# A change to a kernel

A Trainium2 kernel in Tile for eight cores. Each change is traced through the code before it is run; then its result is given, and at the end why.

## The inputs

From the reference program:

~~~python
kernel_name = 'mk_recurrent_d2_jaxref_r8_0ba7a1'
~~~

The reference program's inputs, by name, type and shape, before any split over the cores:

~~~text
L0_attn_x: bfloat16 [4, 256, 512]
L0_attn_wq: bfloat16 [512, 512]
L0_attn_wk: bfloat16 [512, 512]
L0_attn_wv: bfloat16 [512, 512]
L0_attn_wo: bfloat16 [512, 512]
L0_ffn_gate_w: bfloat16 [8, 512]
L0_ffn_gate_b: bfloat16 [8]
L0_ffn_expert_w: bfloat16 [8, 512, 512]
L0_ffn_expert_b: bfloat16 [8, 512]
L1_attn_w_qkv: bfloat16 [768, 512]
L1_attn_b_qkv: bfloat16 [768]
L1_attn_w_dense: bfloat16 [512, 512]
L1_attn_b_dense: bfloat16 [512]
L1_ffn_router_w: bfloat16 [4, 512]
L1_ffn_A: bfloat16 [4, 16, 512]
L1_ffn_B: bfloat16 [4, 512, 16]
~~~

## The kernel

This version passes the check below. Lines that stand in the diff are not repeated here, as marked.

~~~python
import numpy as np
import ml_dtypes
import concourse.bass as bass
from concourse import mybir
from concourse.libnrt import (
    PhysicalAddress,
    get_dma_mask_from_physical,
    logical_to_physical_core_id,
)
F32 = mybir.dt.float32
BF = mybir.dt.bfloat16
H = mybir.dt.float16
U32 = mybir.dt.uint32
ALU = mybir.AluOpType
ACTF = mybir.ActivationFunctionType
AX = mybir.AxisListType
# ... lines 17 to 55 stand in the diff
    me = arm.logical
    rank = me % 8
    dst = me - rank + (rank ^ 1)
    ps, pd = _phys(arm, me), _phys(arm, dst)
    return PhysicalAddress.from_phys(pd), get_dma_mask_from_physical(ps, pd)
def _phys(arm, logical):
    return logical_to_physical_core_id(logical, arm.node_id_4, trn_type="TRN2")
def kernel(tc, ins, outs):
    nc = tc.nc
    v, s, g, te, sy = nc.vector, nc.scalar, nc.gpsimd, nc.tensor, nc.sync
    tab_np, cst_np = _tables()
    tab_d = nc.inline_tensor(tab_np, name="tab_d")
    cst_d = nc.inline_tensor(cst_np, name="cst_d")
# ... lines 69 to 249 stand in the diff
            te.transpose(psg[:, c, :], gw[:, c * 128 : (c + 1) * 128], cst[0:12, 0:12])
        v.tensor_copy(gT[:], psg[:])
        psl = psB.tile([128, 2, 8], F32, name="psb")
        for c in range(4):
# ... lines 254 to 260 stand in the diff
        v.tensor_tensor(lg[:], psl[:, 0, :], t8[:], op=ALU.subtract)
        v.scalar_tensor_tensor(lg[:], lg[:], rs0[:], gb[:], op0=ALU.mult, op1=ALU.add)
        def top(lg):
            m8 = wk.tile([128, 8], F32, name="m8")
            i8 = wk.tile([128, 8], U32, name="i8")
            f8 = wk.tile([128, 8], F32, name="f8")
            v.max(m8[:], lg)
            v.max_index(i8[:], m8[:], lg)
            v.tensor_copy(f8[:], i8[:])
            return m8, f8
# ... lines 271 to 381 stand in the diff
        v.tensor_tensor(df[:, 0:1], m8[:, 1:2], m8[:, 0:1], op=ALU.subtract)
        s.activation(df[:, 1:2], df[:, 0:1], ACTF.Exp)
        v.tensor_scalar(df[:, 2:3], df[:, 1:2], 1.0, None, op0=ALU.add)
        v.reciprocal(df[:, 3:4], df[:, 2:3])
        g4 = wk.tile([128, 2, 4], F32, name="g4")
        v.tensor_scalar(df[:, 2:3], df[:, 3:4], 4.0, None, op0=ALU.mult)
        v.tensor_scalar(g4[:, 0, :], iota8[:, 0:4], f8[:, 1:2], df[:, 1:2], op0=ALU.is_equal, op1=ALU.mult)
        v.scalar_tensor_tensor(g4[:, 1, :], iota8[:, 0:4], f8[:, 0:1], g4[:, 0, :], op0=ALU.is_equal, op1=ALU.add)
# ... lines 390 to 408 stand in the diff
~~~

## The check

Each version is built for the chip and then run in the instruction-level simulator with its race detector on. The run must end, and the outputs must be finite and agree with the reference within bounds. A version can fail by a data race, a semaphore race, a deadlock, NaN or inf, wrong values, a read of memory that it has not written, or a refusal by the build. The simulator fills memory that was never written with NaN and refuses most reads of bytes that still belong to an earlier tile. Tile gives a tile its slot at its first write; tiles of one tag take their slots in the order in which the code first writes them, while other ready work may be reordered; a deadlock over slots is found when the kernel is built. The race detector takes semaphore waits and drains, with what follows from them, as order. Queue order serves between TensorE's matmuls and transposes, except in the row-tile case below; on another engine it does not order a compute instruction's write after an earlier compute instruction's read, whatever the distance. It also counts as data races, when nothing orders them, two engines on one PSUM bank and 32-partition quadrant, reads included; two matmuls from different row tiles of one tiling mode into one bank and quadrant; and two Pool instructions in which different Q7 cores both read or both write the same 16 partitions, the cores being counted from each operand's start partition. A wait on an engine's compute instruction covers its earlier compute instructions. Most reads of SBUF or PSUM bytes last written under another tensor's name are refused, padding included.

## Change 1, to the kernel above

~~~diff
--- before.py
+++ after.py
@@ -17,39 +17,38 @@
 NEG = -1.0e30
 EPS = 1e-5
 def input_shard_spec():
-    return {"L0_attn_x": (("core_a", "core_b"), None, None)}
+    return {
+        "L0_attn_x": (("core_a", "core_b"), None, None),
+        "L0_attn_wq": ("hbm", None),
+        "L0_attn_wk": ("hbm", None),
+        "L0_attn_wv": ("hbm", None),
+        "L1_attn_w_qkv": ("hbm", None),
+        "L1_attn_b_qkv": ("hbm",),
+    }
 def _tables():
-    pos = np.arange(256)
-    th = pos.astype(np.float32)
+    p = np.arange(128)
+    th = np.arange(256).astype(np.float32)
     inv = (1.0 / np.float32(1e6) ** (np.arange(0, 16, 2, dtype=np.float32) / np.float32(16))).astype(np.float32)
     fr = (th[:, None] * inv[None, :]).astype(np.float32)
     emb = np.concatenate([fr, fr], -1)
     c1, s1 = np.cos(emb), np.sin(emb)
     s1 = np.concatenate([-s1[:, :8], s1[:, 8:]], -1)
     c0, s0 = np.cos(th), np.sin(th)
-    tab = np.zeros((8, 128, 48), np.float32)
-    p = np.arange(128)
-    for pid in range(8):
-        h = pid & 1
-        own = np.arange(128) + 128 * h
-        oth = np.arange(128) + 128 * (1 - h)
-        t = tab[pid]
-        t[:, 0], t[:, 1], t[:, 2] = c0[own], s0[own], -s0[own]
-        t[:, 3], t[:, 4], t[:, 5] = c0[oth], s0[oth], -s0[oth]
-        t[:, 6] = NEG if h == 0 else 0.0
-        even = ((p % 32) < 16).astype(np.float32)
-        t[:, 7], t[:, 8] = 0.25 * even, 0.25 * (1 - even)
-        t[:, 9], t[:, 10] = even / 16, (1 - even) / 16
-        t[:, 11] = -0.5
-        t[:, 16:32] = c1[own]
-        t[:, 32:48] = s1[own]
-    tab = tab.reshape(8 * 128, 48)
+    tab = np.zeros((128, 80), np.float32)
+    even = ((p % 32) < 16).astype(np.float32)
+    for b in range(2):
+        r = p + 128 * b
+        tab[:, 3 * b], tab[:, 3 * b + 1], tab[:, 3 * b + 2] = c0[r], s0[r], -s0[r]
+        tab[:, 16 + 16 * b : 32 + 16 * b] = c1[r]
+        tab[:, 48 + 16 * b : 64 + 16 * b] = s1[r]
+    tab[:, 6], tab[:, 7] = 0.25 * even, 0.25 * (1 - even)
+    tab[:, 8], tab[:, 9] = even / 16, (1 - even) / 16
     cst = np.zeros((128, 648), np.float32)
     cst[:, 0:128] = np.eye(128)
     cst[:, 128:256] = np.where(p[None, :] > p[:, None], NEG, 0)
     cst[:, 256:384] = np.where(p[:, None] > p[None, :], NEG, 0)
-    cst[0::32, 384:640] = -1
-    cst[1::32, 512:640] = 1
+    cst[0::32, 384:512] = -1
+    cst[1::32, 512:640] = -1
     cst[:, 640:648] = np.arange(8)[None, :]
     return tab, cst.astype(ml_dtypes.bfloat16)
 def _pair_target(arm):
@@ -69,181 +68,253 @@
     x = ins["L0_attn_x"]
     out = outs[0]
     groups = [list(range(8))]
-    pid = sy.partition_id()
-    half = pid % 2
+    ENG = mybir.EngineType
     with (
         tc.sbuf_pool(name="one", bufs=1) as one,
         tc.sbuf_pool(name="wk", bufs=2) as wk,
-        tc.psum_pool(name="psA", bufs=2) as psA,
-        tc.psum_pool(name="psB", bufs=3) as psB,
+        tc.psum_pool(name="psA", bufs=5) as psA,
+        tc.psum_pool(name="psB", bufs=1) as psB,
+        tc.psum_pool(name="psO", bufs=1) as psO,
         tc.psum_pool(name="psY", bufs=1) as psY,
     ):
         xt = [one.tile([128, 512], BF, name=f"x{b}") for b in range(2)]
-        sy.dma_start(out=xt[0][:], in_=x[0, bass.ds(half * 128, 128), :])
-        sy.dma_start(out=xt[1][:], in_=x[0, bass.ds(128 - half * 128, 128), :])
-        tab = one.tile([128, 48], F32, name="tab")
-        sy.dma_start(out=tab[:], in_=tab_d[bass.ds(pid * 128, 128), :])
+        sy.dma_start(out=xt[0][:], in_=x[0, 0:128, :])
+        s.dma_start(out=xt[1][:], in_=x[0, 128:256, :])
         cst = one.tile([128, 648], BF, name="cst")
         s.dma_start(out=cst[:], in_=cst_d[:, :])
+        tab = one.tile([128, 80], F32, name="tab")
+        s.dma_start(out=tab[:], in_=tab_d[:, :])
         def wT(name, src, rows):
             t = one.tile([128, 4, rows], BF, name=name)
             sy.dma_start_transpose(out=t[:], in_=src)
             return t
-        wkT = wT("wkT", ins["L0_attn_wk"][:, :], 512)
-        wqT = wT("wqT", ins["L0_attn_wq"][:, :], 512)
-        wvT = wT("wvT", ins["L0_attn_wv"][:, :], 512)
-        xTo = wT("xTo", xt[0][:], 128)
+        wkT = wT("wkT", ins["L0_attn_wk"][:, :], 256)
+        wqT = wT("wqT", ins["L0_attn_wq"][:, :], 256)
+        wvT = wT("wvT", ins["L0_attn_wv"][:, :], 256)
+        half = sy.partition_id() % 2
+        xo_ = one.tile([128, 512], BF, name="xown")
+        sy.dma_start(out=xo_[:], in_=x[0, bass.ds(half * 128, 128), :])
+        xTo = wT("xTo", xo_[:], 128)
         ewT = [wT(f"ewT{e}", ins["L0_ffn_expert_w"][e, :, :], 512) for e in range(8)]
         woT = wT("woT", ins["L0_attn_wo"][:, :], 512)
-        wqkvT = wT("wqkvT", ins["L1_attn_w_qkv"][:, :], 768)
+        wqkvT = wT("wqkvT", ins["L1_attn_w_qkv"][:, :], 384)
         aT = wT("aT", ins["L1_ffn_A"][:, :, :].flatten_outer_dims(), 64)
+        wdT = wT("wdT", ins["L1_attn_w_dense"][:, :], 512)
         gw = one.tile([12, 512], BF, name="gw")
-        g.dma_start(out=gw[0:8, :], in_=ins["L0_ffn_gate_w"][:, :])
-        g.dma_start(out=gw[8:12, :], in_=ins["L1_ffn_router_w"][:, :])
         gb = one.tile([128, 8], BF, name="gb")
-        g.dma_start(out=gb[:], in_=ins["L0_ffn_gate_b"][:].unsqueeze(0).to_broadcast([128, 8]))
         eb = one.tile([8, 512], BF, name="eb")
-        g.dma_start(out=eb[:], in_=ins["L0_ffn_expert_b"][:, :])
-        bq = one.tile([1, 768], BF, name="bq")
-        g.dma_start(out=bq[:], in_=ins["L1_attn_b_qkv"][:].unsqueeze(0))
+        bq = one.tile([1, 384], BF, name="bq")
         bd = one.tile([1, 512], BF, name="bd")
-        g.dma_start(out=bd[:], in_=ins["L1_attn_b_dense"][:].unsqueeze(0))
         bn = one.tile([128, 4, 4, 16], BF, name="bn")
+        s.dma_start(out=gw[0:8, :], in_=ins["L0_ffn_gate_w"][:, :])
+        s.dma_start(out=gw[8:12, :], in_=ins["L1_ffn_router_w"][:, :])
+        s.dma_start(out=gb[:], in_=ins["L0_ffn_gate_b"][:].unsqueeze(0).to_broadcast([128, 8]))
+        s.dma_start(out=eb[:], in_=ins["L0_ffn_expert_b"][:, :])
+        sy.dma_start(out=bq[:], in_=ins["L1_attn_b_qkv"][:].unsqueeze(0))
+        sy.dma_start(out=bd[:], in_=ins["L1_attn_b_dense"][:].unsqueeze(0))
         for e in range(4):
-            g.dma_start(out=bn[:, :, e, :], in_=ins["L1_ffn_B"][e, :, :].rearrange("(o p) r -> p o r", p=128))
-        wdn = one.tile([128, 4, 512], BF, name="wdn")
-        s.dma_start(out=wdn[:], in_=ins["L1_attn_w_dense"][:, :].rearrange("(o p) c -> p o c", p=128))
+            sy.dma_start(out=bn[:, :, e, :], in_=ins["L1_ffn_B"][e, :, :].rearrange("(o p) r -> p o r", p=128))
         idb = cst[:, 0:128]
         triS, triT = cst[:, 128:256], cst[:, 256:384]
-        sel = cst[:, 384:640].rearrange("p (b k) -> p b k", b=2)
+        sel = cst[:, 384:640].rearrange("p (e k) -> p e k", e=2)
         idh = one.tile([128, 128], H, name="idh")
         v.tensor_copy(idh[:], idb)
-        iota8 = one.tile([128, 8], F32, name="iota8")
-        v.tensor_copy(iota8[:], cst[:, 640:648])
-        onesb = one.tile([128, 128], BF, name="onesb")
-        v.memset(onesb[:], 1.0)
-        onesz = one.tile([128, 2, 32], BF, name="onesz")
-        v.memset(onesz[:], 0.0)
-        v.memset(onesz[:, 0, 0:16], 1.0)
-        v.memset(onesz[:, 1, 16:32], 1.0)
-        om = tab[:, 6:7]
-        mpads = []
-        for i in range(2):
-            t = one.tile([128, 2, 4, 32], BF, name=f"mpad{i}")
-            g.memset(t[:], 0.0)
-            v.tensor_copy(t[:, :, :, 1], om.unsqueeze(2).to_broadcast([128, 2, 4]))
-            mpads.append(t)
+        mhalf = one.tile([128, 1], F32, name="mhalf")
+        v.memset(mhalf[:], -0.5)
         def layernorm(src, name):
             st = wk.tile([128, 6], F32, name="st")
             mv = one.tile([128, 2], F32, name="mv" + name)
             v.bn_stats(st[:], src)
             v.bn_aggr(mv[:], st[:])
+            rs = one.tile([128, 1], F32, name="rs" + name)
             ve = wk.tile([128, 1], F32, name="ve")
-            rs = one.tile([128, 1], F32, name="rs" + name)
             v.tensor_scalar(ve[:], mv[:, 1:2], EPS, None, op0=ALU.add)
-            g.tensor_tensor(rs[:], ve[:], tab[:, 11:12], op=ALU.pow)
+            g.tensor_tensor(rs[:], ve[:], mhalf[:], op=ALU.pow)
+            return mv, rs
+        def normed(src, mv, rs, name):
             xn = one.tile([128, 512], H, name="xn" + name)
             v.tensor_scalar(xn[:], src, mv[:, 0:1], rs[:], op0=ALU.subtract, op1=ALU.mult)
-            return xn, mv, rs
-        def transpose4(dst, src, ident, dt, copy):
-            ps = psB.tile([128, 4, 128], dt, name="psb")
+            return xn
+        def transpose4(dst, src, copy):
+            ps = psA.tile([128, 4, 128], H, name="psa")
             for c in range(4):
-                te.transpose(ps[:, c, :], src[:, c * 128 : (c + 1) * 128], ident)
+                te.transpose(ps[:, c, :], src[:, c * 128 : (c + 1) * 128], idh[:])
             copy(dst, ps[:])
         def vcopy(d, a):
             v.tensor_copy(d, a)
         def scopy(d, a):
             s.activation(d, a, ACTF.Copy)
+        ms = tc.manual_schedule(engines={ENG.PE})
+        ms.__enter__()
         xnT = one.tile([128, 4, 2, 128], H, name="xnT")
-        ln = []
+        stats = [layernorm(xt[b][:], f"0{b}") for b in range(2)]
         for b in range(2):
-            r = layernorm(xt[b][:], f"0{b}")
-            ln.append(r)
-            transpose4(xnT[:, :, b, :], r[0][:], idh[:], H, scopy)
-        def proj(w, b, cols=512):
-            ps = psB.tile([128, 512], F32, name="psb")
-            for c in range(4):
-                te.matmul(ps[:], lhsT=xnT[:, c, b, :], rhs=w[:, c, :], start=c == 0, stop=c == 3)
+            xn = normed(xt[b][:], *stats[b], f"0{b}")
+            transpose4(xnT[:, :, b, :], xn[:], scopy)
+        iota8 = one.tile([128, 8], F32, name="iota8")
+        g.tensor_copy(iota8[:], cst[:, 640:648])
+        onesb = one.tile([128, 128], BF, name="onesb")
+        g.memset(onesb[:], 1.0)
+        mpad = one.tile([128, 2, 2, 4, 32], BF, name="mpad")
+        g.memset(mpad[:], 0.0)
+        va0 = one.tile([128, 2, 16, 17], H, name="va0")
+        g.memset(va0[:, :, :, 16:17], 1.0)
+        va1 = one.tile([128, 2, 4, 17], H, name="va1")
+        g.memset(va1[:, :, :, 16:17], 1.0)
+        def proj(w):
+            ps = psA.tile([128, 2, 256], F32, name="psa")
+            for b in range(2):
+                for c in range(4):
+                    te.matmul(ps[:, b, :], lhsT=xnT[:, c, b, :], rhs=w[:, c, :], start=c == 0, stop=c == 3, skip_group_check=True)
             return ps
-        def rope0(ps, b):
-            a = wk.tile([128, 256, 2], F32, name="ra")
-            o = wk.tile([128, 256, 2], H, name="ro")
-            pv = ps[:].rearrange("p (n t) -> p n t", t=2)
-            s.activation(a[:], pv, ACTF.Copy, scale=tab[:, 3 * b : 3 * b + 1])
-            v.scalar_tensor_tensor(o[:, :, 0], pv[:, :, 1], tab[:, 3 * b + 2 : 3 * b + 3], a[:, :, 0], op0=ALU.mult, op1=ALU.add)
-            v.scalar_tensor_tensor(o[:, :, 1], pv[:, :, 0], tab[:, 3 * b + 1 : 3 * b + 2], a[:, :, 1], op0=ALU.mult, op1=ALU.add)
-            return o[:].rearrange("p n t -> p (n t)")
-        kT = one.tile([128, 4, 2, 128], H, name="kT0")
-        qz = one.tile([128, 4, 2, 128], H, name="qz0")
-        def make_qz(dst, src, mcol):
-            ps = psB.tile([128, 4, 128], H, name="psb")
-            for c in range(4):
-                te.transpose(ps[:, c, :], src[:, c * 128 : (c + 1) * 128], idh[:])
-            v.tensor_scalar(dst[:, :, 0, :], ps[:], tab[:, mcol : mcol + 1], None, op0=ALU.mult)
-            s.activation(dst[:, :, 1, :], ps[:], ACTF.Copy, scale=tab[:, mcol + 1 : mcol + 2])
-        for b in range(2):
-            kr = rope0(proj(wkT, b), b)
-            transpose4(kT[:, :, b, :], kr, idh[:], H, vcopy)
-        qr = rope0(proj(wqT, 0), 0)
-        make_qz(qz, qr, 7)
-        vz = []
-        for b in range(2):
-            t = one.tile([128, 16, 2, 32], H, name=f"vz0{b}")
-            g.memset(t[:], 0.0)
-            ps = proj(wvT, b)
-            pv = ps[:].rearrange("p (n e d) -> p n e d", e=2, d=16)
-            s.activation(t[:, :, 0, 0:16], pv[:, :, 0, :], ACTF.Copy)
-            v.tensor_copy(t[:, :, 1, 16:32], pv[:, :, 1, :])
-            vz.append(t)
-        def attention(name, qz, kt_of, vz_of):
-            ctxT = one.tile([128, 4, 128], H, name="ctxT" + name)
-            for j in range(4):
-                mp = mpads[j % 2]
-                for h in range(2):
-                    pS = psA.tile([128, 2, 2, 2, 128], F32, name="psa")
-                    for gi in range(2):
-                        gg = 2 * h + gi
-                        r = slice(32 * gg, 32 * gg + 32)
-                        te.matmul(pS[:, gi, :, 0, :], lhsT=idb, rhs=triS.unsqueeze(1).to_broadcast([128, 2, 128]), start=True, stop=False, skip_group_check=True)
-                        for e in range(2):
-                            te.matmul(pS[:, gi, e, :, :], lhsT=qz[r, j, e, :], rhs=kt_of(j)[r, :, :], start=False, stop=True, skip_group_check=True)
-                    mx = wk.tile([128, 2, 2, 2], F32, name="mx")
-                    v.tensor_reduce(mx[:], pS[:], axis=AX.X, op=ALU.max)
-                    v.scalar_tensor_tensor(
-                        mp[:, :, 2 * h : 2 * h + 2, 0].rearrange("p e g -> p g e"),
-                        mx[:, :, :, 1], om, mx[:, :, :, 0], op0=ALU.add, op1=ALU.max)
+        def rope0(ps, name):
+            o = one.tile([128, 2, 128, 2], H, name=name)
+            for b in range(2):
+                a = wk.tile([128, 128, 2], F32, name="ra")
+                pv = ps[:, b, :].rearrange("p (n t) -> p n t", t=2)
+                s.activation(a[:], pv, ACTF.Copy, scale=tab[:, 3 * b : 3 * b + 1])
+                v.scalar_tensor_tensor(o[:, b, :, 0], pv[:, :, 1], tab[:, 3 * b + 2 : 3 * b + 3], a[:, :, 0], op0=ALU.mult, op1=ALU.add)
+                v.scalar_tensor_tensor(o[:, b, :, 1], pv[:, :, 0], tab[:, 3 * b + 1 : 3 * b + 2], a[:, :, 1], op0=ALU.mult, op1=ALU.add)
+            return o[:].rearrange("p b n t -> p b (n t)")
+        def make_kT(src, name):
+            ps = psA.tile([128, 2, 2, 128], H, name="psa")
+            for b in range(2):
+                for j in range(2):
+                    te.transpose(ps[:, j, b, :], src[:, b, j * 128 : (j + 1) * 128], idh[:])
+            kT = one.tile([128, 2, 2, 128], H, name=name)
+            scopy(kT[:], ps[:])
+            return kT
+        def make_qz(src, mcol, name):
+            ps = psA.tile([128, 2, 2, 128], H, name="psa")
+            for b in range(2):
+                for j in range(2):
+                    te.transpose(ps[:, j, b, :], src[:, b, j * 128 : (j + 1) * 128], idh[:])
+            qz = one.tile([128, 2, 2, 2, 128], H, name=name)
+            v.tensor_scalar(qz[:, :, 0, :, :], ps[:], tab[:, mcol : mcol + 1], None, op0=ALU.mult)
+            s.activation(qz[:, :, 1, :, :], ps[:], ACTF.Copy, scale=tab[:, mcol + 1 : mcol + 2])
+            return qz
+        psk = proj(wkT)
+        psq = proj(wqT)
+        kr = rope0(psk, "kr0")
+        psv = proj(wvT)
+        qr = rope0(psq, "qr0")
+        kT0 = make_kT(kr, "kT0")
+        qz0 = make_qz(qr, 6, "qz0")
+        scopy(va0[:, :, :, 0:16], psv[:].rearrange("p b (h d) -> p b h d", d=16))
+        def attention(name, kT, qz, va_of, fill):
+            ctx = one.tile([128, 2, 256], H, name="ctx" + name)
+            ctxT = one.tile([128, 2, 2, 128], H, name="ctxT" + name)
+            mT = one.tile([128, 2, 2, 128], BF, name="mT" + name)
+            rows = [slice(32 * i, 32 * i + 32) for i in range(4)]
+            pts = {}
+            def bank():
+                return psA.tile([128, 2, 2, 128], F32, name="psa")
+            def s_b0(j):
+                ps = [bank(), bank()]
+                for p in range(2):
+                    te.matmul(ps[p][:].rearrange("a b c k -> a (b c) k"), lhsT=idb, rhs=triS.unsqueeze(1).to_broadcast([128, 4, 128]), start=True, stop=False, skip_group_check=True)
+                for gi in range(2):
+                    for e in range(2):
+                        for p in range(2):
+                            r = rows[2 * gi + p]
+                            te.matmul(ps[p][:, gi, e, :], lhsT=qz[r, j, e, 0, :], rhs=kT[r, j, 0, :], start=False, stop=True, skip_group_check=True)
+                for p in range(2):
+                    v.tensor_reduce(mpad[:, j, 0, p::2, 0:2], ps[p][:], axis=AX.X, op=ALU.max)
+            def s_b1(j, gp):
+                ps = [bank(), bank()]
+                for p in range(2):
+                    te.matmul(ps[p][:, :, 1, :], lhsT=idb, rhs=triS.unsqueeze(1).to_broadcast([128, 2, 128]), start=True, stop=False, skip_group_check=True)
+                for e in range(2):
+                    for p in range(2):
+                        r = rows[2 * gp + p]
+                        te.matmul(ps[p][:, e, 0, :], lhsT=qz[r, j, e, 1, :], rhs=kT[r, j, 0, :], start=True, stop=True, skip_group_check=True)
+                        te.matmul(ps[p][:, e, 1, :], lhsT=qz[r, j, e, 1, :], rhs=kT[r, j, 1, :], start=False, stop=True, skip_group_check=True)
+                for p in range(2):
+                    v.tensor_reduce(mpad[:, j, 1, 2 * gp + p, 0:2], ps[p][:].rearrange("a e b k -> a e (b k)"), axis=AX.X, op=ALU.max)
+            def m_t(j):
                 pm = psB.tile([128, 2, 128], BF, name="psb")
+                for b in range(2):
+                    te.transpose(pm[:, b, :], mpad[:, j, b, :, :].rearrange("p g r -> p (g r)"), idb)
+                scopy(mT[:, j, :, :], pm[:])
+            def t_k1(j):
+                ps = [bank(), bank()]
+                for p in range(2):
+                    te.matmul(ps[p][:].rearrange("a b c k -> a (b c) k"), lhsT=idb, rhs=triT.unsqueeze(1).to_broadcast([128, 4, 128]), start=True, stop=False, skip_group_check=True)
+                for gi in range(2):
+                    for p in range(2):
+                        r = rows[2 * gi + p]
+                        te.matmul(ps[p][:, gi, :, :], lhsT=kT[r, j, 1, :], rhs=qz[r, j, :, 1, :], start=False, stop=False, skip_group_check=True)
+                    for e in range(2):
+                        for p in range(2):
+                            r = rows[2 * gi + p]
+                            te.matmul(ps[p][:, gi, e, :], lhsT=sel[r, e, :], rhs=mT[r, j, 1, :], start=False, stop=True, skip_group_check=True)
+                for p in range(2):
+                    pt = wk.tile([128, 2, 2, 128], BF, name=f"pt1{p}")
+                    s.activation(pt[:], ps[p][:], ACTF.Exp)
+                    pts[j, 1, p] = pt
+            def t_k0(j, gp):
+                ps = [bank(), bank()]
+                for p in range(2):
+                    te.matmul(ps[p][:, :, 0, :], lhsT=idb, rhs=triT.unsqueeze(1).to_broadcast([128, 2, 128]), start=True, stop=False, skip_group_check=True)
                 for e in range(2):
-                    te.transpose(pm[:, e, :], mp[:, e, :, :].rearrange("p g r -> p (g r)"), idb)
-                mT = wk.tile([128, 2, 128], BF, name="mT")
-                v.tensor_copy(mT[:], pm[:])
-                pO = psB.tile([128, 2, 128], F32, name="psb")
-                pts = []
-                for h in range(2):
-                    pT = psA.tile([128, 2, 2, 2, 128], F32, name="psa")
-                    for gi in range(2):
-                        gg = 2 * h + gi
-                        r = slice(32 * gg, 32 * gg + 32)
-                        te.matmul(pT[:, gi, 0, :, :], lhsT=idb, rhs=triT.unsqueeze(1).to_broadcast([128, 2, 128]), start=True, stop=False, skip_group_check=True)
-                        for bk in range(2):
-                            te.matmul(pT[:, gi, bk, :, :], lhsT=kt_of(j)[r, bk, :], rhs=qz[r, j, :, :], start=False, stop=False, skip_group_check=True)
-                            te.matmul(pT[:, gi, bk, :, :], lhsT=sel[r, bk, :], rhs=mT[r, :, :], start=False, stop=True, skip_group_check=True)
-                    pt = wk.tile([128, 2, 2, 2, 128], BF, name=f"pt{h}")
-                    s.activation(pt[:], pT[:], ACTF.Exp)
-                    pts.append(pt)
-                for w in range(2):
-                    for h in range(2):
-                        for gi in range(2):
-                            gg = 2 * h + gi
-                            r = slice(32 * gg, 32 * gg + 32)
-                            for i, (bk, e) in enumerate([(0, 0), (0, 1), (1, 0), (1, 1)]):
-                                lh = vz_of(bk, j, gg, e) if w == 0 else onesz[:, e, :]
-                                te.matmul(pO[r, w, :], lhsT=lh, rhs=pts[h][:, gi, bk, e, :], start=(i == 0 and w == 0), stop=i == 3, skip_group_check=True, tile_position=(0, 32 * gg))
-                rec = wk.tile([128, 128], F32, name="rec")
-                v.reciprocal(rec[:], pO[:, 1, :])
-                v.tensor_tensor(ctxT[:, j, :], pO[:, 0, :], rec[:], op=ALU.mult)
+                    for p in range(2):
+                        r = rows[2 * gp + p]
+                        te.matmul(ps[p][:, e, 0, :], lhsT=kT[r, j, 0, :], rhs=qz[r, j, e, 0, :], start=False, stop=False, skip_group_check=True)
+                        te.matmul(ps[p][:, e, 1, :], lhsT=kT[r, j, 0, :], rhs=qz[r, j, e, 1, :], start=True, stop=False, skip_group_check=True)
+                for e in range(2):
+                    for p in range(2):
+                        r = rows[2 * gp + p]
+                        te.matmul(ps[p][:, e, :, :], lhsT=sel[r, e, :], rhs=mT[r, j, :, :], start=False, stop=True, skip_group_check=True)
+                for p in range(2):
+                    gg = 2 * gp + p
+                    pt = wk.tile([128, 2, 2, 128], BF, name=f"pt0{gg}")
+                    s.activation(pt[:], ps[p][:], ACTF.Exp)
+                    pts[j, 0, gg] = pt
+            def pv(j):
+                po = psO.tile([128, 2, 8, 17], F32, name="pso")
+                for gg in range(4):
+                    for e in range(2):
+                        h = 2 * gg + e
+                        te.matmul(po[:, 0, h, :], lhsT=pts[j, 0, gg][:, e, 0, :], rhs=va_of(0, 8 * j + h), start=True, stop=True, skip_group_check=True)
+                        te.matmul(po[:, 1, h, :], lhsT=pts[j, 0, gg][:, e, 1, :], rhs=va_of(0, 8 * j + h), start=True, stop=False, skip_group_check=True)
+                        te.matmul(po[:, 1, h, :], lhsT=pts[j, 1, gg % 2][:, gg // 2, e, :], rhs=va_of(1, 8 * j + h), start=False, stop=True, skip_group_check=True)
+                rec = wk.tile([128, 2, 8], F32, name="rec")
+                v.reciprocal(rec[:], po[:, :, :, 16])
+                for b in range(2):
+                    v.tensor_tensor(ctx[:, b, j * 128 : (j + 1) * 128].rearrange("p (h d) -> p h d", d=16), po[:, b, :, 0:16], rec[:, b, :].unsqueeze(2).to_broadcast([128, 8, 16]), op=ALU.mult)
+            def ctx_t(j):
+                pc = psB.tile([128, 2, 128], H, name="psb")
+                for b in range(2):
+                    te.transpose(pc[:, b, :], ctx[:, b, j * 128 : (j + 1) * 128], idh[:])
+                scopy(ctxT[:, :, j, :], pc[:])
+            s_b0(0)
+            s_b1(0, 0)
+            s_b1(0, 1)
+            fill(2)
+            m_t(0)
+            s_b0(1)
+            t_k0(0, 0)
+            fill(4)
+            s_b1(1, 0)
+            t_k0(0, 1)
+            fill(4)
+            s_b1(1, 1)
+            t_k1(0)
+            fill(4)
+            m_t(1)
+            pv(0)
+            fill(4)
+            t_k0(1, 0)
+            fill(3)
+            t_k0(1, 1)
+            ctx_t(0)
+            fill(3)
+            t_k1(1)
+            fill(4)
+            pv(1)
+            fill(40)
+            ctx_t(1)
             return ctxT
-        ctx0 = attention("0", qz, lambda j: kT[:, j, :, :], lambda bk, j, gg, e: vz[bk][:, 4 * j + gg, e, :])
         gT = one.tile([128, 4, 12], BF, name="gT")
         psg = psB.tile([128, 4, 12], BF, name="psb")
         for c in range(4):
@@ -254,7 +325,7 @@
             te.matmul(psl[:, 0, :], lhsT=xTo[:, c, :], rhs=gT[:, c, 0:8], start=c == 0, stop=c == 3)
         for c in range(4):
             te.matmul(psl[:, 1, :], lhsT=onesb[:], rhs=gT[:, c, 0:8], start=c == 0, stop=c == 3)
-        mv0, rs0 = ln[0][1], ln[0][2]
+        mv0, rs0 = layernorm(xo_[:], "own")
         t8 = wk.tile([128, 8], F32, name="t8")
         v.tensor_scalar(t8[:], psl[:, 1, :], mv0[:, 0:1], None, op0=ALU.mult)
         lg = wk.tile([128, 8], F32, name="lg")
@@ -271,111 +342,84 @@
         _, f8 = top(lg[:])
         oh = one.tile([128, 8], BF, name="oh")
         v.tensor_scalar(oh[:], iota8[:], f8[:, 0:1], None, op0=ALU.is_equal)
-        pso = psB.tile([8, 128], BF, name="psb")
-        te.transpose(pso[:], oh[:], idb)
+        dg = one.tile([128, 8, 128], BF, name="dg")
+        g.tensor_tensor(dg[:], idb.unsqueeze(1).to_broadcast([128, 8, 128]), oh[:].unsqueeze(2).to_broadcast([128, 8, 128]), op=ALU.mult)
         ohT = one.tile([8, 128], BF, name="ohT")
-        v.tensor_copy(ohT[:], pso[:])
-        dg = one.tile([128, 8, 128], BF, name="dg")
-        v.tensor_tensor(dg[:], idb.unsqueeze(1).to_broadcast([128, 8, 128]), oh[:].unsqueeze(2).to_broadcast([128, 8, 128]), op=ALU.mult)
-        psd = psA.tile([128, 2, 4, 128], F32, name="psa")
-        for i in range(2):
-            te.matmul(psd[:, i, :, :], lhsT=onesb[:], rhs=dg[:, 4 * i : 4 * i + 4, :], start=True, stop=True)
         ohB = one.tile([128, 8, 128], H, name="ohB")
-        s.activation(ohB[:], psd[:].rearrange("p a b t -> p (a b) t"), ACTF.Copy)
         xe = one.tile([128, 8, 4, 128], H, name="xe")
-        for e in range(8):
-            g.tensor_tensor(xe[:, e, :, :], xnT[:, :, 0, :], ohB[:, e, :].unsqueeze(1).to_broadcast([128, 4, 128]), op=ALU.mult)
         psy = psY.tile([128, 512], F32, name="psy")
-        te.matmul(psy[:], lhsT=ohT[:], rhs=eb[:], start=True, stop=False)
-        for e in range(8):
-            for c in range(4):
-                te.matmul(psy[:], lhsT=xe[:, e, c, :], rhs=ewT[e][:, c, :], start=False, stop=(e == 7 and c == 3))
-        def gated(psy_ap, pss_ap, xin, xout, name):
+        hg = g.partition_id() % 2
+        def moe_steps():
+            pso = psB.tile([8, 128], BF, name="psb")
+            te.transpose(pso[:], oh[:], idb)
+            v.tensor_copy(ohT[:], pso[:])
+            for i in range(2):
+                psd = psB.tile([128, 4, 128], F32, name="psb")
+                te.matmul(psd[:], lhsT=onesb[:], rhs=dg[:, 4 * i : 4 * i + 4, :], start=True, stop=True)
+                scopy(ohB[:, 4 * i : 4 * i + 4, :], psd[:])
+                for e in range(4 * i, 4 * i + 4):
+                    g.tensor_tensor(xe[:, e, :, :].unsqueeze(2), xnT[:, :, bass.ds(hg, 1), :], ohB[:, e, :].unsqueeze(1).unsqueeze(1).to_broadcast([128, 4, 1, 128]), op=ALU.mult)
+                yield
+            te.matmul(psy[:], lhsT=ohT[:], rhs=eb[:], start=True, stop=False)
+            for e in range(8):
+                for c in range(4):
+                    te.matmul(psy[:], lhsT=xe[:, e, c, :], rhs=ewT[e][:, c, :], start=False, stop=(e == 7 and c == 3))
+                    yield
+        moe = moe_steps()
+        def fill(n):
+            for _ in range(n):
+                if next(moe, 0) == 0:
+                    break
+        cT0 = attention("0", kT0, qz0, lambda b, h: va0[:, b, h, :], fill)
+        def silu_u(ps, name):
             th = wk.tile([128, 512], F32, name="th")
-            s.activation(th[:], psy_ap, ACTF.Tanh, scale=0.5)
+            s.activation(th[:], ps, ACTF.Tanh, scale=0.5)
             u = wk.tile([128, 512], F32, name="u")
-            v.scalar_tensor_tensor(u[:], th[:], 1.0, psy_ap, op0=ALU.add, op1=ALU.mult)
-            w = wk.tile([128, 512], F32, name="w")
-            v.scalar_tensor_tensor(w[:], u[:], 0.5, pss_ap, op0=ALU.mult, op1=ALU.mult)
-            v.tensor_tensor(xout, w[:], xin, op=ALU.add)
-        pss = psB.tile([128, 512], F32, name="psb")
-        for c in range(4):
-            te.matmul(pss[:], lhsT=ctx0[:, c, :], rhs=woT[:, c, :], start=c == 0, stop=c == 3)
-        x1 = one.tile([128, 512], F32, name="x1")
-        gated(psy[:], pss[:], xt[0][:], x1[:], "0")
-        wdT = one.tile([128, 4, 512], BF, name="wdT")
-        wdp = one.tile([128, 4, 4, 8, 16], BF, name="wdp")
-        for j in range(4):
-            g.tensor_copy(wdp[:, :, j, :, :], wdn[:].rearrange("p o (k j d) -> p o k j d", j=4, d=16)[:, :, :, j, :])
-        for j in range(4):
-            ps = psB.tile([128, 512], BF, name="psb")
-            for ob in range(4):
-                src = wdp[:, ob, j, :, :].rearrange("p k d -> p (k d)")
-                te.transpose(ps[:, ob * 128 : (ob + 1) * 128], src, idb)
-            scopy(wdT[:, j, :], ps[:])
+            v.scalar_tensor_tensor(u[:], th[:], 1.0, ps, op0=ALU.add, op1=ALU.mult)
+            return u
+        u0 = silu_u(psy[:], "0")
+        cF = [one.tile([128, 4, 128], H, name=f"cF{i}") for i in range(2)]
+        xF = one.tile([128, 2, 4, 128], H, name="xF")
+        every = one.tile([128, 8, 512], BF, name="every")
+        g.tensor_copy(every[0:1, 0, 0:1], wdT[0:1, 0, 0:1])
+        g.tensor_copy(every[0:1, 0, 1:2], aT[0:1, 0, 0:1])
+        cc_cm = tc.collective(replica_groups=groups, shared_outs=[cF[0][:], cF[1][:], xF[:], every[:]], sems=4)
+        cc = cc_cm.__enter__()
+        def swap(k, dst_of, src_of, own_src_of):
+            sem = cc.sems[k]
+            for arm in tc.SwitchCoreId([ENG.Pool], n=512):
+                pa, mask = _pair_target(arm)
+                h = (arm.logical % 8) & 1
+                cc.remote_dma(dst_of(h), src_of(1 - h), remote_sem=sem, pid=pa.pnc, routing_id=pa.rid, dma_engine_mask=mask)
+                g.tensor_copy(dst_of(h), own_src_of(h))
+                cc.wait_inc(sem, bin(mask).count("1"), acquire=[dst_of(1 - h)])
+        swap(0, lambda h: cF[0][:, 2 * h : 2 * h + 2, :], lambda b: cT0[:, b, :, :], lambda b: cT0[:, b, :, :])
         psb_ = psB.tile([64, 512], BF, name="psb")
         for ob in range(4):
             te.transpose(psb_[:, ob * 128 : (ob + 1) * 128], bn[:, ob, :, :].rearrange("p e r -> p (e r)"), idb)
         bT = one.tile([64, 512], BF, name="bT")
         scopy(bT[:], psb_[:])
-        xn1, _, _ = layernorm(x1[:], "1")
+        pss = psA.tile([128, 512], F32, name="psa")
+        for c in range(4):
+            te.matmul(pss[:], lhsT=cF[0][:, c, :], rhs=woT[:, c, :], start=c == 0, stop=c == 3)
+        def gated(u, pss_ap, xin, xout):
+            w = wk.tile([128, 512], F32, name="w")
+            v.scalar_tensor_tensor(w[:], u[:], 0.5, pss_ap, op0=ALU.mult, op1=ALU.mult)
+            v.tensor_tensor(xout, w[:], xin, op=ALU.add)
+        x1 = one.tile([128, 512], F32, name="x1")
+        gated(u0, pss[:], xo_[:], x1[:])
+        mv1, rs1 = layernorm(x1[:], "1")
+        xn1 = normed(x1[:], mv1, rs1, "1")
         xn1T = one.tile([128, 4, 128], H, name="xn1T")
-        transpose4(xn1T[:], xn1[:], idh[:], H, vcopy)
-        wv4 = wqkvT[:].rearrange("p c (k m) -> p c k m", k=8)
-        bq4 = bq[:].rearrange("p (k m) -> p k m", k=8)
-        pskv = psB.tile([128, 8, 32], F32, name="psb")
-        for c in range(4):
-            te.matmul(pskv[:], lhsT=xn1T[:, c, :], rhs=wv4[:, c, :, 64:96], start=c == 0, stop=False)
-        te.matmul(pskv[:], lhsT=onesb[0:1, :], rhs=bq4[:, :, 64:96], start=False, stop=True)
-        psq = psB.tile([128, 8, 64], F32, name="psb")
-        for c in range(4):
-            te.matmul(psq[:], lhsT=xn1T[:, c, :], rhs=wv4[:, c, :, 0:64], start=c == 0, stop=False)
-        te.matmul(psq[:], lhsT=onesb[0:1, :], rhs=bq4[:, :, 0:64], start=False, stop=True)
-        kv = [one.tile([128, 2, 128], H, name=f"kv{i}") for i in range(2)]
-        c16, s16 = tab[:, 16:32], tab[:, 32:48]
-        def rope1(dst, src, n):
-            t1 = wk.tile([128, n, 16], H, name=f"r1_{n}")
-            t2 = wk.tile([128, n, 16], H, name=f"r2_{n}")
-            v.tensor_tensor(t1[:], src, c16.unsqueeze(1).to_broadcast([128, n, 16]), op=ALU.mult)
-            v.tensor_tensor(t2[:, :, 0:8], src[:, :, 8:16], s16[:, 0:8].unsqueeze(1).to_broadcast([128, n, 8]), op=ALU.mult)
-            v.tensor_tensor(t2[:, :, 8:16], src[:, :, 0:8], s16[:, 8:16].unsqueeze(1).to_broadcast([128, n, 8]), op=ALU.mult)
-            v.tensor_tensor(dst, t1[:], t2[:], op=ALU.add)
-        rope1(kv[0][:, 0, :].rearrange("p (k d) -> p k d", d=16), pskv[:, :, 0:16], 8)
-        s.activation(kv[0][:, 1, :].rearrange("p (k d) -> p k d", d=16), pskv[:, :, 16:32], ACTF.Copy)
-        every = one.tile([128, 8, 512], BF, name="every")
-        cc_cm = tc.collective(replica_groups=groups, shared_outs=[kv[1][:], every[:]], sems=2)
-        cc = cc_cm.__enter__()
-        if True:
-            for arm in tc.SwitchCoreId([mybir.EngineType.Pool], n=512):
-                pa, mask = _pair_target(arm)
-                cc.remote_dma(kv[1][:], kv[0][:], remote_sem=cc.sems[0], pid=pa.pnc, routing_id=pa.rid, dma_engine_mask=mask)
-                cc.wait_inc(cc.sems[0], bin(mask).count("1"), acquire=[kv[1][:]])
-        qr1 = one.tile([128, 4, 8, 16], H, name="qr1")
-        qtmp = one.tile([128, 32, 16], H, name="qtmp")
-        rope1(qtmp[:], psq[:].rearrange("p k (j d) -> p (k j) d", d=16), 32)
-        g.tensor_copy(qr1[:].rearrange("p j k d -> p k j d"), qtmp[:].rearrange("p (k j) d -> p k j d", j=4))
-        qz1 = one.tile([128, 4, 2, 128], H, name="qz1")
-        make_qz(qz1, qr1[:].rearrange("p j k d -> p (j k d)"), 9)
-        kT1 = one.tile([128, 2, 128], H, name="kT1")
-        vz1 = []
-        for b in range(2):
-            ps = psB.tile([128, 128], H, name="psb")
-            te.transpose(ps[:], kv[b][:, 0, :], idh[:])
-            v.tensor_copy(kT1[:, b, :], ps[:])
-            t = one.tile([128, 4, 2, 32], H, name=f"vz1{b}")
-            g.memset(t[:], 0.0)
-            vv = kv[b][:, 1, :].rearrange("p (n e d) -> p n e d", e=2, d=16)
-            g.tensor_copy(t[:, :, 0, 0:16], vv[:, :, 0, :])
-            g.tensor_copy(t[:, :, 1, 16:32], vv[:, :, 1, :])
-            vz1.append(t)
-        ctx1 = attention("1", qz1, lambda j: kT1[:], lambda bk, j, gg, e: vz1[bk][:, gg, e, :])
-        psr = psB.tile([128, 2, 64], F32, name="psb")
+        transpose4(xn1T[:], xn1[:], vcopy)
+        swap(1, lambda h: xF[:, h, :, :], lambda b: xn1T[:], lambda b: xn1T[:])
+        psr = psO.tile([128, 2, 64], F32, name="pso")
         for c in range(4):
             te.matmul(psr[:, 0, :], lhsT=xn1T[:, c, :], rhs=aT[:, c, :], start=c == 0, stop=c == 3)
         for c in range(4):
             te.matmul(psr[:, 1, 0:4], lhsT=xn1T[:, c, :], rhs=gT[:, c, 8:12], start=c == 0, stop=c == 3)
         lg4 = one.tile([128, 8], F32, name="lg4")
-        v.memset(lg4[:], -3.0e38)
+        g.memset(lg4[:], -3.0e38)
         v.tensor_copy(lg4[:, 0:4], psr[:, 1, 0:4])
         m8, f8 = top(lg4[:])
         df = wk.tile([128, 4], F32, name="df")
@@ -390,19 +434,56 @@
         v.tensor_scalar(g4[:, 0, :], g4[:, 1, :], df[:, 2:3], None, op0=ALU.mult)
         mid = wk.tile([128, 4, 16], BF, name="mid")
         v.tensor_tensor(mid[:], psr[:, 0, :].rearrange("p (e r) -> p e r", e=4), g4[:, 0, :].unsqueeze(2).to_broadcast([128, 4, 16]), op=ALU.mult)
-        psm = psB.tile([64, 128], BF, name="psb")
-        te.transpose(psm[:], mid[:].rearrange("p e r -> p (e r)"), idb)
         midT = wk.tile([64, 128], BF, name="midT")
-        v.tensor_copy(midT[:], psm[:])
+        def lora_steps():
+            psm = psB.tile([64, 128], BF, name="psb")
+            te.transpose(psm[:], mid[:].rearrange("p e r -> p (e r)"), idb)
+            v.tensor_copy(midT[:], psm[:])
+            yield
+            te.matmul(psd1[:], lhsT=midT[:], rhs=bT[:], start=True, stop=True)
+            yield
         psd1 = psY.tile([128, 512], F32, name="psy")
-        te.matmul(psd1[:], lhsT=midT[:], rhs=bT[:], start=True, stop=True)
-        pss1 = psB.tile([128, 512], F32, name="psb")
-        for c in range(4):
-            te.matmul(pss1[:], lhsT=ctx1[:, c, :], rhs=wdT[:, c, :], start=c == 0, stop=False)
-        te.matmul(pss1[:], lhsT=onesb[0:1, :], rhs=bd[:], start=False, stop=True)
+        kr1 = one.tile([128, 2, 256], H, name="kr1")
+        qr1 = one.tile([128, 2, 256], H, name="qr1")
+        pq = []
+        for b in range(2):
+            ps = psA.tile([128, 4, 6, 16], F32, name="psa")
+            pf = ps[:].rearrange("p k m d -> p (k m d)")
+            for c in range(4):
+                te.matmul(pf, lhsT=xF[:, b, c, :], rhs=wqkvT[:, c, :], start=c == 0, stop=False)
+            te.matmul(pf, lhsT=onesb[0:1, :], rhs=bq[:], start=False, stop=True)
+            pq.append(ps)
+        for b in range(2):
+            ps = pq[b]
+            c16, s16 = tab[:, 16 + 16 * b : 32 + 16 * b], tab[:, 48 + 16 * b : 64 + 16 * b]
+            def bc(a, n):
+                return a.unsqueeze(1).unsqueeze(1).to_broadcast([128, 4, 5, n])
+            t1 = wk.tile([128, 4, 5, 16], H, name="r1")
+            t2 = wk.tile([128, 4, 5, 16], H, name="r2")
+            v.tensor_tensor(t1[:], ps[:, :, 0:5, :], bc(c16, 16), op=ALU.mult)
+            v.tensor_tensor(t2[:, :, :, 0:8], ps[:, :, 0:5, 8:16], bc(s16[:, 0:8], 8), op=ALU.mult)
+            v.tensor_tensor(t2[:, :, :, 8:16], ps[:, :, 0:5, 0:8], bc(s16[:, 8:16], 8), op=ALU.mult)
+            v.tensor_tensor(qr1[:, b, :].rearrange("p (k i d) -> p k i d", k=4, d=16), t1[:, :, 0:4, :], t2[:, :, 0:4, :], op=ALU.add)
+            v.tensor_tensor(
+                kr1[:, b, :].rearrange("p (k i d) -> p k i d", k=4, d=16),
+                t1[:, :, 4:5, :].to_broadcast([128, 4, 4, 16]), t2[:, :, 4:5, :].to_broadcast([128, 4, 4, 16]), op=ALU.add)
+            s.activation(va1[:, b, :, 0:16], ps[:, :, 5, :], ACTF.Copy)
+        kT1 = make_kT(kr1, "kT1")
+        qz1 = make_qz(qr1, 8, "qz1")
+        lora = lora_steps()
+        def fill1(n):
+            next(lora, 0)
+        cT1 = attention("1", kT1, qz1, lambda b, h: va1[:, b, h // 4, :], fill1)
+        u1 = silu_u(psd1[:], "1")
+        swap(2, lambda h: cF[1][:, 2 * h : 2 * h + 2, :], lambda b: cT1[:, b, :, :], lambda b: cT1[:, b, :, :])
+        pss1 = psA.tile([128, 512], F32, name="psa")
+        te.matmul(pss1[:], lhsT=onesb[0:1, :], rhs=bd[:], start=True, stop=False)
+        for c in range(4):
+            te.matmul(pss1[:], lhsT=cF[1][:, c, :], rhs=wdT[:, c, :], start=False, stop=c == 3)
         xo = one.tile([128, 512], BF, name="xo")
-        gated(psd1[:], pss1[:], x1[:], xo[:], "1")
-        inc = cc.remote_dma_broadcast_einops(every[:], xo[:], remote_sem=cc.sems[1], repeat="R p f -> S p R f")
-        cc.wait_inc(cc.sems[1], inc, acquire=[every[:]])
+        gated(u1, pss1[:], x1[:], xo[:])
+        ms.__exit__(None, None, None)
+        inc = cc.remote_dma_broadcast_einops(every[:], xo[:], remote_sem=cc.sems[3], repeat="R p f -> S p R f")
+        cc.wait_inc(cc.sems[3], inc, acquire=[every[:]])
         cc_cm.__exit__(None, None, None)
         sy.dma_start(out=out[:, :, :].rearrange("b (h p) f -> p (b h) f", p=128), in_=every[:])
~~~

### Trace

1. Diff in order.
 - Shard spec: `wq/wk/wv`, `w_qkv` and `b_qkv` become shards along `"hbm"`, half to each core of a pair.
 - `_tables`: one `[128, 80]` table; `sel` rows become -1 at rows 0 and 1 of each 32.
 - Pools: psA 5, psB 1, psO 1, psY 1.
 - Loads: `xown`, smaller `wkT/wqT/wvT` (256 rows), `wqkvT` (384), `wdT` by DMA transpose.
 - Norm and RoPE for both 128-row blocks; PE is under `manual_schedule`.
 - `attention` is rewritten as `s_b0`, `s_b1`, `m_t`, `t_k0`, `t_k1`, `pv`, `ctx_t`, with `fill` interleaving MoE matmuls.
 - The gate takes its statistics from `xo_`; `dg` moves to Pool; `xe` uses a register slice.
 - Three `swap` calls on `cc.sems[0..2]`, and the final broadcast on `sems[3]`.
 - Layer 1 projection, RoPE and LoRA are reordered.

2. Pool sizes. A psA tile is at most `[128, 2, 2, 128] F32` = 512 × 4 = 2048 bytes, one bank. 5 + 1 + 1 + 1 = 8 banks, exactly the PSUM size. `po` is 2 × 8 × 17 × 4 = 1088 bytes and fits. There is no build refusal for space in PSUM. The largest SBUF items are `ewT` at 8 × 4 KiB and `xe` and `every` at 8 KiB each, far below 208 KiB.

3. Can slots deadlock with psB at one buffer? `psg` is read by `v.tensor_copy(gT[:], psg[:])` before `psl` is written. `pso` and each `psd` are copied out by DVE or ACT within their own step, before the following `yield`. `m_t` and `ctx_t` write `pm` and `pc`, then copy them. Each psB tile is drained by an instruction that needs no later PE work, so the one slot turns over. For psA, `psk`, `psq` and `psv` hold three of five; `make_kT` and `make_qz` take the other two. `s_b0` takes two, drained by `v.tensor_reduce`. No cycle shows.

4. Are the new shapes and first writes sound? `mpad[:, j, 0, p::2, 0:2]` is `[128, 2, 2]`, matching the reduction of `[128, 2, 2, 128]` over X. Unwritten columns come from `g.memset(mpad[:], 0.0)`. The ones column of `va0` is set by `g.memset(va0[:, :, :, 16:17], 1.0)`, and the other 16 columns by `scopy(va0[...0:16], ...)`. `va1` is alike. `fill` is defined before `attention` is called. Nothing unwritten is read here.

5. `s_b0(0)`, run by hand, with 32-row operands `r = rows[2 * gi + p]`. First, both banks get a full K = 128 matmul: `lhsT=idb ... start=True`. Then:
 - gi=0: e=0 p=0 rows 0–31 into `ps[0][:, 0, 0, :]`; p=1 rows 32–63 into `ps[1]`; e=1 likewise.
 - gi=1: e=0 p=0 uses `rows[2]`, partitions 64–95, into `ps[0][:, 1, 0, :]`; p=1 uses `rows[3]`, 96–127, into `ps[1]`.
 So `ps[0]`, a single 2 KiB bank, is written from row tile 0 and then from row tile 64, across all four output quadrants. Both are K = 32, M = 128, one tiling mode.

6. Does anything order those two? The matmuls between them are for the other bank, from row tile 32; there is no drain or wait between gi=0 and gi=1. `manual_schedule` on PE fixes issue order only. The check grants TensorE queue order except across row tiles. The Trainium skill's PSUM page says different row tiles may not access one bank at the same time, that software must synchronise them, and that two such writes raise the collision error. Distinct columns do not help, as the conflict is by bank and quadrant. The removed code had `pS[:, gi, ...]` with one bank per gi, so each bank saw one row tile. This is a data race on every schedule, at the first `s_b0`.

7. The same question for the siblings. `s_b1` and `t_k0` use `rows[2 * gp + p]` with gp fixed, so bank p sees one row tile each. `t_k1` loops gi inside one pair of banks, so it repeats the fault: `rows[p]`, then `rows[2 + p]`, into `ps[p]`.

8. Written bits in `t_k0(0, 0)`, bank `ps[0]`. The mask goes in with `start=True` on `[:, :, 0, :]`. For e=0, `[0, 0]` accumulates with `start=False`; then `[0, 1]` has `start=True`. By the Trainium skill's PSUM page such a start clears the bits of the whole 2 KiB bank in the written quadrants. For e=1, `[1, 0]` with `start=False` then overwrites the mask. Then `[1, 1]` starts again and clears the rest. The `sel` matmul with `start=False` on `[0, :, :]` finds clear bits and replaces the scores by -m instead of adding. That gives wrong probabilities for even heads and a lost mask for odd ones.

9. The same in `s_b1`: the second `start=True` drops the mask for `[e, 1]`. There only the maximum is affected, and a maximum without the mask is still a usable shift.

10. `pv`: `po[:, 0, h]` is a closed single group, and `po[:, 1, h]` starts and accumulates directly after, so no open group loses its bits. `proj` finishes b=0 before b=1 starts. Both hold.

11. The swaps: each arm sends `src_of(1 - h)` into the peer's `dst_of(h)`, copies its own half, then waits with `acquire=[dst_of(1 - h)]` on a semaphore not shared with another swap. The received and copied halves are disjoint. The builder's handling of the collective is not printed and is not guessed at.

12. Ranking. The row-tile conflict in `s_b0` is certain, comes early in layer 0 and is reported while the simulation runs. The lost bits in `t_k0` come later and would show only in the final comparison. The expectation is a failure by data race, with wrong values as the second candidate.

Verdict before the run: it fails with a data race (chance of passing: 8 in 100).

### Result

The version failed with a data race.

~~~text
concourse.bass_interp.WorkerRaceCondition: Worker process crashed during simulation: 1 (exit code 1), 2 (exit code 1), 3 (exit code 1), 4 (exit code 1), 5 (exit code 1), 6 (exit code 1), 7 (exit code 1), 8 (exit code 1)
Worker 1 raised bass_rust.PsumBankConflict: PSUM bank conflict (core 0): PE WRITE(psa_330) and the earlier PE WRITE(psa_330) both use PSUM bank 3, partitions 0-31, and nothing orders them: the earlier instruction is PE instruction #114 and engine PE is only synchronized with PE instructions through #88. PSUM collision: two Tensor Engine matmuls from different row tiles (stationary operands at SBUF partitions 0 and 64, tiling mode 32x128) write the same PSUM bank quadrant (partitions 0-127 and 0-127) without ordering. The PE array runs different row tiles of one tiling mode concurrently; on trn [cut]
Prior Instruction I-336 :  PE Matmult out=[dt.float32@psa_330_set+128:[[512, 128], [1, 128]]] in=[dt.float16@kT0_271_set:[[512, 32], [1, 128]], dt.float16@qz0_278_set+256:[[1024, 32], [1, 128]]] start_tensor_calc=False stop_tensor_calc=True tile_size=(32, 128) tile_position=(0, 0) ldweights=False  layer=timed_kernel
Current Instruction I-338 :  PE Matmult out=[dt.float32@psa_330_set+256:[[512, 128], [1, 128]]] in=[dt.float16@kT0_271_set+32768:[[512, 32], [1, 128]], dt.float16@qz0_278_set+65536:[[1024, 32], [1, 128]]] start_tensor_calc=False stop_tensor_calc=True tile_size=(32, 128) tile_position=(64, 0) ldweights=False  layer=timed_kernel
Prior Instruction Traceback:
File "kernel.py", line 373, in kernel
cT0 = attention("0", kT0, qz0, lambda b, h: va0[:, b, h, :], fill)
File "kernel.py", line 290, in attention
s_b0(0)
File "kernel.py", line 220, in s_b0
te.matmul(ps[p][:, gi, e, :], lhsT=qz[r, j, e, 0, :], rhs=kT[r, j, 0, :], start=False, stop=True, skip
~~~

## Trying a fix

Steps 5 and 6 found it: I-336 (PE #114, row tile 0, `psa_330` offset 128) and I-338 (row tile 64, offset 256) share bank 3, unordered past #88. Give each row tile its own bank, also in `t_k1` (step 7); clear bits once per bank (steps 8, 9).

~~~diff
--- before.py
+++ after.py
@@ -211,14 +211,14 @@
                 return psA.tile([128, 2, 2, 128], F32, name="psa")
             def s_b0(j):
-                ps = [bank(), bank()]
-                for p in range(2):
-                    te.matmul(ps[p][:].rearrange("a b c k -> a (b c) k"), lhsT=idb, rhs=triS.unsqueeze(1).to_broadcast([128, 4, 128]), start=True, stop=False, skip_group_check=True)
                 for gi in range(2):
+                    ps = [bank(), bank()]
+                    for p in range(2):
+                        te.matmul(ps[p][:, 0, :, :], lhsT=idb, rhs=triS.unsqueeze(1).to_broadcast([128, 2, 128]), start=True, stop=False, skip_group_check=True)
                     for e in range(2):
                         for p in range(2):
                             r = rows[2 * gi + p]
-                            te.matmul(ps[p][:, gi, e, :], lhsT=qz[r, j, e, 0, :], rhs=kT[r, j, 0, :], start=False, stop=True, skip_group_check=True)
-                for p in range(2):
-                    v.tensor_reduce(mpad[:, j, 0, p::2, 0:2], ps[p][:], axis=AX.X, op=ALU.max)
+                            te.matmul(ps[p][:, 0, e, :], lhsT=qz[r, j, e, 0, :], rhs=kT[r, j, 0, :], start=False, stop=True, skip_group_check=True)
+                    for p in range(2):
+                        v.tensor_reduce(mpad[:, j, 0, 2 * gi + p, 0:2], ps[p][:, 0, :, :], axis=AX.X, op=ALU.max)
             def s_b1(j, gp):
                 ps = [bank(), bank()]
@@ -228,5 +228,5 @@
                     for p in range(2):
                         r = rows[2 * gp + p]
-                        te.matmul(ps[p][:, e, 0, :], lhsT=qz[r, j, e, 1, :], rhs=kT[r, j, 0, :], start=True, stop=True, skip_group_check=True)
+                        te.matmul(ps[p][:, e, 0, :], lhsT=qz[r, j, e, 1, :], rhs=kT[r, j, 0, :], start=False, stop=True, skip_group_check=True)
                         te.matmul(ps[p][:, e, 1, :], lhsT=qz[r, j, e, 1, :], rhs=kT[r, j, 1, :], start=False, stop=True, skip_group_check=True)
                 for p in range(2):
@@ -238,19 +238,20 @@
                 scopy(mT[:, j, :, :], pm[:])
             def t_k1(j):
-                ps = [bank(), bank()]
                 for p in range(2):
-                    te.matmul(ps[p][:].rearrange("a b c k -> a (b c) k"), lhsT=idb, rhs=triT.unsqueeze(1).to_broadcast([128, 4, 128]), start=True, stop=False, skip_group_check=True)
+                    pt = wk.tile([128, 2, 2, 128], BF, name=f"pt1{p}")
+                    pts[j, 1, p] = pt
                 for gi in range(2):
+                    ps = [bank(), bank()]
+                    for p in range(2):
+                        te.matmul(ps[p][:, 0, :, :], lhsT=idb, rhs=triT.unsqueeze(1).to_broadcast([128, 2, 128]), start=True, stop=False, skip_group_check=True)
                     for p in range(2):
                         r = rows[2 * gi + p]
-                        te.matmul(ps[p][:, gi, :, :], lhsT=kT[r, j, 1, :], rhs=qz[r, j, :, 1, :], start=False, stop=False, skip_group_check=True)
+                        te.matmul(ps[p][:, 0, :, :], lhsT=kT[r, j, 1, :], rhs=qz[r, j, :, 1, :], start=False, stop=False, skip_group_check=True)
                     for e in range(2):
                         for p in range(2):
                             r = rows[2 * gi + p]
-                            te.matmul(ps[p][:, gi, e, :], lhsT=sel[r, e, :], rhs=mT[r, j, 1, :], start=False, stop=True, skip_group_check=True)
-                for p in range(2):
-                    pt = wk.tile([128, 2, 2, 128], BF, name=f"pt1{p}")
-                    s.activation(pt[:], ps[p][:], ACTF.Exp)
-                    pts[j, 1, p] = pt
+                            te.matmul(ps[p][:, 0, e, :], lhsT=sel[r, e, :], rhs=mT[r, j, 1, :], start=False, stop=True, skip_group_check=True)
+                    for p in range(2):
+                        s.activation(pts[j, 1, p][:, gi, :, :], ps[p][:, 0, :, :], ACTF.Exp)
             def t_k0(j, gp):
                 ps = [bank(), bank()]
@@ -261,5 +262,5 @@
                         r = rows[2 * gp + p]
                         te.matmul(ps[p][:, e, 0, :], lhsT=kT[r, j, 0, :], rhs=qz[r, j, e, 0, :], start=False, stop=False, skip_group_check=True)
-                        te.matmul(ps[p][:, e, 1, :], lhsT=kT[r, j, 0, :], rhs=qz[r, j, e, 1, :], start=True, stop=False, skip_group_check=True)
+                        te.matmul(ps[p][:, e, 1, :], lhsT=kT[r, j, 0, :], rhs=qz[r, j, e, 1, :], start=False, stop=False, skip_group_check=True)
                 for e in range(2):
                     for p in range(2):
~~~

Each score bank now sees one row tile between readers, and only the full-array mask clears its bits, so unmasked columns overwrite and masked ones add. Each call takes four half-used banks in two pairs, released by `tensor_reduce` or `Exp`; the pool stays at five and the PSUM total at eight banks. The main risk is a fault in the swaps or in layer 1, which the early stop at the first `s_b0` left untested. Chance of passing: 66 in 100.

The patched version passed the check.

The run confirms that the patched version passes; it was not run on a chip. The row-tile fault is cured by placement, not by an added wait. Given up is the packing of both `gi` into one bank. "Each call takes four half-used banks" holds only for `s_b0` and `t_k1`; `s_b1` and `t_k0` still take two full ones. No run tested the `t_k1` hunk or the two `start=False` hunks alone.

## Why change 1 failed

Two matmuls from different row tiles of one tiling mode may not write one bank and quadrant unordered; the message and the Trainium skill's PSUM page both state it. Before the change, `pS[:, gi, ...]` spanned 2 KiB, so each `gi` had its own bank.

On a chip, the page measured error 1004 for such writes at 4 or more fp32 columns per matmul; these write 128.

The trace in hindsight. The forecast was right, by the right cause. Steps 5 and 6 decided it, with the right tiles, bank and missing order.

Step 8 is partly false: "a lost mask for odd ones" understates it. `[1, 1]` with `start=True` also clears the bits of `[1, 0]`, so the `sel` matmul replaces its scores too; only `[1, 1]` accumulates.

Step 11 is false at "then waits": `cc.wait_inc` executes nothing by default; this core's later accesses of the acquired half wait.

Step 9's "usable shift" was not run. The fault of steps 8 and 9 is absent from the patched version, whose score matmuls after the mask all have `start=False`. No message ever showed that fault: the failing run stopped at the first `s_b0`, before it. The pass shows that nothing else in the swaps or in layer 1 fails this check.

To carry over. When row-tiled matmuls are regrouped into fewer PSUM banks, list for each bank and 32-partition quadrant the start partition of the stationary operand of every matmul that writes it: two from different row tiles of one tiling mode, with nothing ordering them, collide, even on disjoint columns.
